# Reordered start-up of the fused shared and routed expert kernel: loads, input split and scaling, and the shared expert's unit order

A Trainium2 kernel in raw Bass, reviewed for correctness before it was run.

## The reference

~~~python
import numpy as np
import jax
import jax.numpy as jnp
def _softmax(x, axis=-1):
    return jax.nn.softmax(x, axis=axis)
def _gelu(x):
    return jax.nn.gelu(x, approximate=True)
def _silu(x):
    return jax.nn.silu(x)
def _sigmoid(x):
    return jax.nn.sigmoid(x)
def _layernorm(x, axis=-1, eps=1e-05):
    m = jnp.mean(x, axis=axis, keepdims=True)
    v = jnp.var(x, axis=axis, keepdims=True)
    return (x - m) / jnp.sqrt(v + eps)
def _scatter_add(tgt, idx, src, axis=0):
    return tgt.at[idx].add(src)
def _segment_sum(src, seg, n):
    return jax.ops.segment_sum(src, seg, n)
kernel_name = 'mk_cond_resid_d1_seqx_r8_4de8da'
def setup_inputs(seed: int=0):
    np.random.seed(seed)
    _w = jnp.asarray
    def _rec_inputs():
        import jax
        import jax.numpy as jnp
        _rk = jax.random.key(seed)
        x = -0.0005207 + 1.001 * jax.random.normal(jax.random.fold_in(_rk, 1), (8, 128, 128), jnp.float32)
        _lenS = 128 - jax.random.randint(jax.random.fold_in(_rk, 7), (8,), 0, max(1, 128 // 4) + 1, jnp.int32)
        _lenS2 = 128 - jax.random.randint(jax.random.fold_in(_rk, 8), (8,), 0, max(1, 128 // 4) + 1, jnp.int32)
        fside_Bx8_0 = jax.random.uniform(jax.random.fold_in(_rk, 11), (8, 8), jnp.float32, 0.0, 0.556406)
        condB_sharedgateprob = jax.random.uniform(jax.random.fold_in(_rk, 12), (8,), jnp.float32, 0.0, 0.794948)
        return (x, fside_Bx8_0, condB_sharedgateprob)
    x, fside_Bx8_0, condB_sharedgateprob = _rec_inputs()
    def _L0_cond_setup():
        import jax, jax.numpy as jnp
        import numpy as np
        E, B, S, D, F = (8, 2, 128, 128, 512)
        key = jax.random.key(seed)
        ks = jax.random.split(key, 9)
        sc_d = 1.0 / np.sqrt(D)
        sc_f = 1.0 / np.sqrt(F)
        hidden_states = jax.random.normal(ks[0], (B, S, D), dtype=jnp.float32)
        gating_probs = jax.nn.softmax(jax.random.normal(ks[1], (B, E), dtype=jnp.float32), axis=-1)
        shared_gate_prob = jax.nn.sigmoid(jax.random.normal(ks[2], (B, 1), dtype=jnp.float32))
        Wg = jax.random.normal(ks[3], (E, D, F), dtype=jnp.float32) * sc_d
        Wu = jax.random.normal(ks[4], (E, D, F), dtype=jnp.float32) * sc_d
        Wd = jax.random.normal(ks[5], (E, F, D), dtype=jnp.float32) * sc_f
        Sg = jax.random.normal(ks[6], (D, F), dtype=jnp.float32) * sc_d
        Su = jax.random.normal(ks[7], (D, F), dtype=jnp.float32) * sc_d
        Sd = jax.random.normal(ks[8], (F, D), dtype=jnp.float32) * sc_f
        return {'hidden_states': hidden_states, 'gating_probs': gating_probs, 'shared_gate_prob': shared_gate_prob, 'Wg': Wg, 'Wu': Wu, 'Wd': Wd, 'Sg': Sg, 'Su': Su, 'Sd': Sd}
    _L0_cond_all = _L0_cond_setup()
    _L0_cond_in = {k: v for k, v in _L0_cond_all.items() if k in ('Wg', 'Wu', 'Wd', 'Sg', 'Su', 'Sd')}
    del _L0_cond_all
    return {'x': x, 'fside_Bx8_0': fside_Bx8_0, 'condB_sharedgateprob': condB_sharedgateprob, 'L0_cond_Wg': _L0_cond_in['Wg'], 'L0_cond_Wu': _L0_cond_in['Wu'], 'L0_cond_Wd': _L0_cond_in['Wd'], 'L0_cond_Sg': _L0_cond_in['Sg'], 'L0_cond_Su': _L0_cond_in['Su'], 'L0_cond_Sd': _L0_cond_in['Sd']}
def reference(x, fside_Bx8_0, condB_sharedgateprob, L0_cond_Wg, L0_cond_Wu, L0_cond_Wd, L0_cond_Sg, L0_cond_Su, L0_cond_Sd):
    import jax
    import jax.numpy as jnp
    def _L0_cond_ref(hidden_states, gating_probs, shared_gate_prob, Wg, Wu, Wd, Sg, Su, Sd):
        import jax, jax.numpy as jnp
        import numpy as np
        E, B, S, D, F = (8, 2, 128, 128, 512)
        h = hidden_states
        g = jnp.einsum('bsd,edf->ebsf', h, Wg)
        u = jnp.einsum('bsd,edf->ebsf', h, Wu)
        expert_outs = jnp.einsum('ebsf,efd->ebsd', jax.nn.silu(g) * u, Wd)
        expert_output = jnp.einsum('be,ebsd->bsd', gating_probs, expert_outs)
        shared = jnp.einsum('bsf,fd->bsd', jax.nn.silu(h @ Sg) * (h @ Su), Sd)
        sg = shared_gate_prob[:, :, None]
        return (1.0 - sg) * expert_output + sg * shared
    x = x + _L0_cond_ref(x, fside_Bx8_0, condB_sharedgateprob[:, None], L0_cond_Wg, L0_cond_Wu, L0_cond_Wd, L0_cond_Sg, L0_cond_Su, L0_cond_Sd)
    return x
_drawn_inputs = setup_inputs
def setup_inputs(seed=0):
    import zlib
    import numpy as np
    out = dict(_drawn_inputs(seed))
    spreads = {}
    factors = {}
    for name, (base, spread) in spreads.items():
        noise = np.random.default_rng([zlib.crc32(name.encode()), seed]).standard_normal(out[name].shape)
        drawn = base * np.exp(spread * noise) if base else spread * noise
        out[name] = jnp.asarray(drawn.astype(out[name].dtype))
    for name, factor in factors.items():
        out[name] = (out[name] * factor).astype(out[name].dtype)
    return out
~~~

## The kernel before

This version passed the check below.

~~~python
from contextlib import ExitStack
import concourse.bass as bass
from concourse import mybir
FP32 = mybir.dt.float32
FP32R = mybir.dt.float32r
BF16 = mybir.dt.bfloat16
ALU = mybir.AluOpType
ACT = mybir.ActivationFunctionType
P = 128
HALVES = 2
LAG = 2
BANKS = 2
HB = 4
GATE, UP, DOWN = range(3)
DMA = 16
WARM_UP = 9
def build(nc, x, gates, shared_gate, Wg, Wu, Wd, Sg, Su, Sd, out):
    B, S, D = x.shape
    E, _, F = Wg.shape
    assert S == P and D == P and F % P == 0
    NF = F // P
    UNITS = NF * HALVES
    HBATCH = B // HALVES
    N = HBATCH * S
    PAIRS = E // 2
    LAST = (E + 1) * UNITS - 1
    assert E % 2 == 0 and UNITS % HB == 0 and UNITS % BANKS == 0
    ctx = ExitStack()
    with ctx:
        def sbuf(name, shape, dtype):
            return ctx.enter_context(nc.sbuf_tensor(name, shape, dtype))
        def sem(name):
            return ctx.enter_context(nc.semaphore(name))
        x_nat = sbuf("x_nat", [P, B, D], FP32)
        x_t = sbuf("x_t", [P, HALVES, N], FP32)
        x_hi = sbuf("x_hi", [P, HALVES, N], FP32R)
        x_lo = sbuf("x_lo", [P, HALVES, N], FP32R)
        xs = sbuf("xs", [P, HALVES, N], FP32)
        xs_hi = [sbuf(f"xs_hi{i}", [P, HALVES, N], FP32R) for i in range(2)]
        xs_lo = [sbuf(f"xs_lo{i}", [P, HALVES, N], FP32R) for i in range(2)]
        w_raw = [sbuf(f"w_raw{i}", [P, NF, 3, P], FP32) for i in range(2)]
        w_hi = [sbuf(f"w_hi{i}", [P, NF, 3, P], FP32R) for i in range(2)]
        w_lo = [sbuf(f"w_lo{i}", [P, NF, 3, P], FP32R) for i in range(2)]
        silu = [sbuf(f"silu{i}", [P, N], FP32) for i in range(2)]
        h_hi = [sbuf(f"h_hi{i}", [P, N], FP32R) for i in range(HB)]
        h_lo = [sbuf(f"h_lo{i}", [P, N], FP32R) for i in range(HB)]
        gates_sb = sbuf("gates_sb", [P, B, E], FP32)
        sg_sb = sbuf("sg_sb", [P, B], FP32)
        not_sg = sbuf("not_sg", [P, B], FP32)
        coef = sbuf("coef", [P, E + 1, B], FP32)
        ident = sbuf("ident", [P, P], FP32)
        zeros = sbuf("zeros", [P, N], BF16)
        table = sbuf("table", [P, 1], FP32)
        y_t = sbuf("y_t", [P, HALVES, N], FP32)
        out_sb = sbuf("out_sb", [P, B, D], FP32)
        def banks(name, n):
            return [ctx.enter_context(nc.psum_tensor(f"{name}{i}", [P, N], FP32)) for i in range(n)]
        y_ps = banks("y_ps", HALVES)
        g_ps = banks("g_ps", BANKS)
        u_ps = banks("u_ps", BANKS)
        h_ps = banks("h_ps", BANKS)
        x_loaded = [sem(f"x_loaded{h}") for h in range(HALVES)]
        gates_loaded = sem("gates_loaded")
        first_w_loaded = [sem(f"first_w_loaded{k}") for k in range(3)]
        w_loaded = [sem(f"w_loaded{i}") for i in range(2)]
        zeros_set = sem("zeros_set")
        ident_zeroed = sem("ident_zeroed")
        ident_built = sem("ident_built")
        one_minus = sem("one_minus")
        coef_ready = sem("coef_ready")
        x_transposed = sem("x_transposed")
        x_hi_done = sem("x_hi_done")
        x_lo_done = sem("x_lo_done")
        x_t_done = sem("x_t_done")
        first_xs_done = sem("first_xs_done")
        first_xs_lo_done = sem("first_xs_lo_done")
        first_w_hi_done = sem("first_w_hi_done")
        first_gate_lo_done = sem("first_gate_lo_done")
        first_w_lo_done = sem("first_w_lo_done")
        xs_done = sem("xs_done")
        xs_hi_done = sem("xs_hi_done")
        xs_lo_done = sem("xs_lo_done")
        w_hi_done = sem("w_hi_done")
        w_lo_done = sem("w_lo_done")
        gate_done = sem("gate_done")
        up_done = sem("up_done")
        silu_done = sem("silu_done")
        hidden_done = sem("hidden_done")
        h_hi_done = sem("h_hi_done")
        h_lo_done = sem("h_lo_done")
        down_done = sem("down_done")
        y_copied = sem("y_copied")
        y_transposed = sem("y_transposed")
        out_ready = sem("out_ready")
        out_stored = sem("out_stored")
        x_view = x.rearrange("b s d -> s b d")
        out_view = out.rearrange("b s d -> s b d")
        def half(t, h):
            return t[:, h * HBATCH:(h + 1) * HBATCH, :]
        def in_slices(w):
            return w.rearrange("d (n j) -> d n j", j=P)
        def in_rows(w):
            return w.rearrange("(n p) d -> p n d", p=P)
        def f32(t):
            return t.bitcast(FP32)
        block = ctx.enter_context(nc.Block())
        @block.sync
        def _(sp):
            sp.dma_start(half(x_nat, 0), half(x_view, 0)).then_inc(x_loaded[0], DMA)
            sp.dma_start(half(x_nat, 1), half(x_view, 1)).then_inc(x_loaded[1], DMA)
            sp.dma_start(w_raw[0][:, :, DOWN, :], in_rows(Sd)).then_inc(first_w_loaded[DOWN], DMA)
            def load_expert(r, buf):
                sp.dma_start(w_raw[buf][:, :, GATE, :], in_slices(Wg[r])).then_inc(w_loaded[buf], DMA)
                sp.dma_start(w_raw[buf][:, :, UP, :], in_slices(Wu[r])).then_inc(w_loaded[buf], DMA)
                sp.dma_start(w_raw[buf][:, :, DOWN, :], in_rows(Wd[r])).then_inc(w_loaded[buf], DMA)
            load_expert(0, 1)
            sp.wait_ge(first_w_hi_done, 3)
            sp.wait_ge(first_gate_lo_done, 1)
            sp.wait_ge(first_w_lo_done, 2)
            load_expert(1, 0)
            with sp.Fori(0, PAIRS - 1) as i:
                sp.wait_ge(w_lo_done, 2 * NF * i + NF)
                load_expert(2 * i + 2, 1)
                sp.wait_ge(w_lo_done, 2 * NF * i + 2 * NF)
                load_expert(2 * i + 3, 0)
            for h in range(HALVES):
                sp.wait_ge(out_ready, h + 1)
                sp.dma_start(half(out_view, h), half(out_sb, h)).then_inc(out_stored, DMA)
            sp.wait_ge(out_stored, HALVES * DMA)
        @block.gpsimd
        def _(pool):
            pool.memset(ident[:, :], 0.0).then_inc(ident_zeroed, 1)
            pool.wait_ge(ident_zeroed, 1)
            pool.affine_select(out=ident[:, :], in_=ident[:, :], compare_op=ALU.not_equal, fill=1.0,
                               base=0, pattern=[[-1, P]], channel_multiplier=1).then_inc(ident_built, 1)
            for k in (UP, DOWN):
                pool.wait_ge(first_w_hi_done, k + 1)
                pool.tensor_tensor(w_lo[0][:, :, k, :], w_raw[0][:, :, k, :], f32(w_hi[0][:, :, k, :]),
                                   ALU.subtract).then_inc(first_w_lo_done, 1)
            def prepare(e, buf, halves_before, slices_before, second):
                for h in range(HALVES):
                    pool.wait_ge(xs_hi_done, halves_before + h + 1)
                    if second:
                        pool.wait_ge(xs_lo_done, halves_before - HALVES + h + 1)
                    else:
                        pool.wait_ge(first_xs_lo_done, h + 1)
                    c = coef[:, e, h * HBATCH:(h + 1) * HBATCH]
                    pool.tensor_tensor(
                        xs[:, h, :].rearrange("p (b s) -> p b s", b=HBATCH),
                        x_t[:, h, :].rearrange("p (b s) -> p b s", b=HBATCH),
                        c.unsqueeze(2).to_broadcast([P, HBATCH, S]), ALU.mult).then_inc(xs_done, 1)
                def slice_lo(n):
                    pool.wait_ge(w_hi_done, slices_before + n + 1)
                    pool.tensor_tensor(w_lo[buf][:, n, :, :], w_raw[buf][:, n, :, :],
                                       f32(w_hi[buf][:, n, :, :]), ALU.subtract).then_inc(w_lo_done, 1)
                slice_lo(0)
                for h in range(HALVES):
                    pool.wait_ge(xs_hi_done, halves_before + HALVES + h + 1)
                    pool.tensor_tensor(xs_lo[buf][:, h, :], xs[:, h, :], f32(xs_hi[buf][:, h, :]),
                                       ALU.subtract).then_inc(xs_lo_done, 1)
                for n in range(1, NF):
                    slice_lo(n)
            pool.wait_ge(x_t_done, HALVES)
            pool.wait_ge(coef_ready, 2)
            prepare(1, 1, 0, 0, second=False)
            with pool.Fori(0, PAIRS - 1) as i:
                for q in range(2):
                    prepare(2 * i + 2 + q, q, 2 * HALVES * i + HALVES * (q + 1),
                            2 * NF * i + NF * (q + 1), second=True)
            prepare(E, 0, HALVES * (E - 1), NF * (E - 1), second=True)
        @block.scalar
        def _(act):
            act.dma_start(w_raw[0][:, :, GATE, :], in_slices(Sg)).then_inc(first_w_loaded[GATE], DMA)
            act.dma_start(w_raw[0][:, :, UP, :], in_slices(Su)).then_inc(first_w_loaded[UP], DMA)
            act.dma_start(sg_sb[:, :], shared_gate.partition_broadcast(P)).then_inc(gates_loaded, DMA)
            act.dma_start(gates_sb[:, :, :], gates.partition_broadcast(P)).then_inc(gates_loaded, DMA)
            act.wait_ge(zeros_set, 1)
            act.activation(table[:, :], zeros[:, 0:1], ACT.Silu)
            def first_hi(k):
                act.wait_ge(first_w_loaded[k], DMA)
                act.activation(w_hi[0][:, :, k, :], w_raw[0][:, :, k, :], ACT.Copy)\
                   .then_inc(first_w_hi_done, 1)
            def first_x_hi(h):
                act.wait_ge(x_transposed, h + 1)
                act.activation(x_hi[:, h, :], h_ps[h][:, :], ACT.Copy).then_inc(x_hi_done, 1)
            def first_xs_hi(h):
                act.wait_ge(first_xs_done, h + 1)
                act.activation(xs_hi[0][:, h, :], xs[:, h, :], ACT.Copy).then_inc(xs_hi_done, 1)
            first_hi(GATE)
            first_x_hi(0)
            first_hi(UP)
            first_xs_hi(0)
            first_x_hi(1)
            first_xs_hi(1)
            first_hi(DOWN)
            def xs_hi_half(h, buf, halves_before):
                act.wait_ge(xs_done, halves_before + h + 1)
                act.activation(xs_hi[buf][:, h, :], xs[:, h, :], ACT.Copy).then_inc(xs_hi_done, 1)
            def w_hi_slice(n, buf, loads):
                act.wait_ge(w_loaded[buf], 3 * DMA * loads)
                act.activation(w_hi[buf][:, n, :, :], w_raw[buf][:, n, :, :], ACT.Copy)\
                   .then_inc(w_hi_done, 1)
            def expert(base, nxt, first=False):
                for k in range(UNITS):
                    act.wait_ge(gate_done, base + k + 1)
                    if not first or k >= 2:
                        act.wait_ge(hidden_done, base + k - 1)
                    act.activation(silu[k % 2][:, :], g_ps[k % BANKS][:, :], ACT.Silu)\
                       .then_inc(silu_done, 1)
                    if nxt is not None and k >= LAG:
                        buf, halves_before, loads = nxt
                        if k == LAG and not first:
                            act.wait_ge(down_done, base)
                        if k == LAG:
                            w_hi_slice(0, buf, loads)
                        elif k <= LAG + HALVES:
                            xs_hi_half(k - LAG - 1, buf, halves_before)
                        else:
                            w_hi_slice(k - LAG - HALVES, buf, loads)
                    act.wait_ge(hidden_done, base + k + 1)
                    if not first or k >= HB:
                        act.wait_ge(down_done, base + k - HB + 1)
                    act.activation(h_hi[k % HB][:, :], h_ps[k % BANKS][:, :], ACT.Copy)\
                       .then_inc(h_hi_done, 1)
            expert(0, (1, 0, 1), first=True)
            with act.Fori(0, PAIRS - 1) as i:
                base = 2 * UNITS * i + UNITS
                expert(base, (0, 2 * HALVES * i + HALVES, i + 1))
                expert(base + UNITS, (1, 2 * HALVES * i + 2 * HALVES, i + 2))
            expert((E - 1) * UNITS, (0, (E - 1) * HALVES, PAIRS))
            expert(E * UNITS, None)
            for h in range(HALVES):
                act.wait_ge(down_done, LAST + h)
                act.activation(y_t[:, h, :], y_ps[h][:, :], ACT.Copy).then_inc(y_copied, 1)
        @block.vector
        def _(dve):
            dve.memset(zeros[:, :], 0.0).then_inc(zeros_set, 1)
            dve.wait_ge(gates_loaded, 2 * DMA)
            dve.tensor_copy(coef[:, 0, :], sg_sb[:, :]).then_inc(coef_ready, 1)
            dve.tensor_scalar(not_sg[:, :], sg_sb[:, :], -1.0, 1.0, ALU.mult, ALU.add)\
               .then_inc(one_minus, 1)
            dve.wait_ge(one_minus, 1)
            dve.tensor_tensor(coef[:, 1:, :].rearrange("p e b -> p b e"), gates_sb[:, :, :],
                              not_sg[:, :].unsqueeze(2).to_broadcast([P, B, E]), ALU.mult)\
               .then_inc(coef_ready, 1)
            dve.wait_ge(first_w_hi_done, GATE + 1)
            dve.tensor_tensor(w_lo[0][:, :, GATE, :], w_raw[0][:, :, GATE, :],
                              f32(w_hi[0][:, :, GATE, :]), ALU.subtract).then_inc(first_gate_lo_done, 1)
            dve.wait_ge(coef_ready, 1)
            for h in range(HALVES):
                dve.wait_ge(x_transposed, h + 1)
                dve.wait_ge(x_hi_done, h + 1)
                dve.tensor_tensor(x_lo[:, h, :], h_ps[h][:, :], f32(x_hi[:, h, :]), ALU.subtract)\
                   .then_inc(x_lo_done, 1)
                c = coef[:, 0, h * HBATCH:(h + 1) * HBATCH]
                dve.tensor_tensor(xs[:, h, :].rearrange("p (b s) -> p b s", b=HBATCH),
                                  h_ps[h][:, :].rearrange("p (b s) -> p b s", b=HBATCH),
                                  c.unsqueeze(2).to_broadcast([P, HBATCH, S]), ALU.mult)\
                   .then_inc(first_xs_done, 1)
                dve.wait_ge(first_xs_done, h + 1)
                dve.wait_ge(xs_hi_done, h + 1)
                dve.tensor_tensor(xs_lo[0][:, h, :], xs[:, h, :], f32(xs_hi[0][:, h, :]), ALU.subtract)\
                   .then_inc(first_xs_lo_done, 1)
            for h in range(HALVES):
                dve.tensor_copy(x_t[:, h, :], h_ps[h][:, :]).then_inc(x_t_done, 1)
            def hidden(n, k, first=False):
                dve.wait_ge(silu_done, n + 1)
                dve.wait_ge(up_done, n + 1)
                if not first:
                    dve.wait_ge(h_lo_done, n - BANKS + 1)
                else:
                    dve.wait_ge(x_t_done, k + 1)
                dve.tensor_tensor(h_ps[k % BANKS][:, :], silu[k % 2][:, :], u_ps[k % BANKS][:, :],
                                  ALU.mult).then_inc(hidden_done, 1)
            def hidden_lo(n, k):
                dve.wait_ge(h_hi_done, n + 1)
                dve.tensor_tensor(h_lo[k % HB][:, :], h_ps[k % BANKS][:, :], f32(h_hi[k % HB][:, :]),
                                  ALU.subtract).then_inc(h_lo_done, 1)
            for k in range(UNITS):
                hidden(k, k, first=k < BANKS)
                if k >= 1:
                    hidden_lo(k - 1, k - 1)
            with dve.Fori(1, E + 1) as e:
                for k in range(UNITS):
                    hidden(UNITS * e + k, k)
                    hidden_lo(UNITS * e + k - 1, (k - 1) % UNITS)
            hidden_lo(LAST, UNITS - 1)
            for h in range(HALVES):
                dve.wait_ge(y_transposed, h + 1)
                dve.tensor_tensor(half(out_sb, h), h_ps[h][:, :].rearrange("p (b d) -> p b d", b=HBATCH),
                                  half(x_nat, h), ALU.add).then_inc(out_ready, 1)
        @block.tensor
        def _(pe):
            pe.wait_ge(zeros_set, 1)
            for _ in range(WARM_UP):
                pe.matmul(y_ps[0][:, :], zeros[:, 0:P], zeros[:, :], start=True, stop=True)
            pe.wait_ge(ident_built, 1)
            for h in range(HALVES):
                pe.wait_ge(x_loaded[h], DMA)
                for b in range(HBATCH):
                    last = pe.transpose(h_ps[h][:, b * S:(b + 1) * S], x_nat[:, h * HBATCH + b, :],
                                        ident[:, :])
                last.then_inc(x_transposed, 1)
            def down(n, k, buf, begin=False, end=False):
                f, h = divmod(k, HALVES)
                hi, lo = w_hi[buf][:, f, DOWN, :], w_lo[buf][:, f, DOWN, :]
                pe.wait_ge(h_hi_done, n + 1)
                pe.matmul(y_ps[h][:, :], hi, h_hi[k % HB][:, :], start=begin, stop=False)
                pe.matmul(y_ps[h][:, :], lo, h_hi[k % HB][:, :], start=False, stop=False)
                pe.wait_ge(h_lo_done, n + 1)
                pe.matmul(y_ps[h][:, :], hi, h_lo[k % HB][:, :], start=False, stop=end)\
                  .then_inc(down_done, 1)
            def shared_expert():
                for k in range(UNITS):
                    f, h = divmod(k, HALVES)
                    g, u = g_ps[k % BANKS], u_ps[k % BANKS]
                    if k >= BANKS:
                        pe.wait_ge(silu_done, k - BANKS + 1)
                    pe.wait_ge(first_w_hi_done, GATE + 1)
                    pe.wait_ge(x_hi_done, h + 1)
                    pe.matmul(g[:, :], w_hi[0][:, f, GATE, :], x_hi[:, h, :], start=True, stop=False)
                    pe.wait_ge(first_gate_lo_done, 1)
                    pe.matmul(g[:, :], w_lo[0][:, f, GATE, :], x_hi[:, h, :], start=False, stop=False)
                    pe.wait_ge(x_lo_done, h + 1)
                    pe.matmul(g[:, :], w_hi[0][:, f, GATE, :], x_lo[:, h, :], start=False, stop=True)\
                      .then_inc(gate_done, 1)
                    if k >= BANKS:
                        pe.wait_ge(hidden_done, k - BANKS + 1)
                    pe.wait_ge(first_w_hi_done, UP + 1)
                    pe.wait_ge(xs_hi_done, h + 1)
                    pe.matmul(u[:, :], w_hi[0][:, f, UP, :], xs_hi[0][:, h, :], start=True, stop=False)
                    pe.wait_ge(first_w_lo_done, 1)
                    pe.matmul(u[:, :], w_lo[0][:, f, UP, :], xs_hi[0][:, h, :], start=False, stop=False)
                    pe.wait_ge(first_xs_lo_done, h + 1)
                    pe.matmul(u[:, :], w_hi[0][:, f, UP, :], xs_lo[0][:, h, :], start=False, stop=True)\
                      .then_inc(up_done, 1)
                    if k == LAG:
                        pe.wait_ge(first_w_hi_done, DOWN + 1)
                        pe.wait_ge(first_w_lo_done, 2)
                    if k >= LAG:
                        down(k - LAG, k - LAG, 0, begin=k - LAG < HALVES)
            def routed_expert(base, buf, halves_before, slices_before):
                for k in range(UNITS):
                    f, h = divmod(k, HALVES)
                    g, u = g_ps[k % BANKS], u_ps[k % BANKS]
                    if h == 0:
                        pe.wait_ge(w_lo_done, slices_before + f + 1)
                    if f == 0:
                        pe.wait_ge(xs_lo_done, halves_before + h + 1)
                    pe.wait_ge(silu_done, base + k - BANKS + 1)
                    hi, lo = w_hi[buf][:, f, GATE, :], w_lo[buf][:, f, GATE, :]
                    pe.matmul(g[:, :], hi, x_hi[:, h, :], start=True, stop=False)
                    pe.matmul(g[:, :], hi, x_lo[:, h, :], start=False, stop=False)
                    pe.matmul(g[:, :], lo, x_hi[:, h, :], start=False, stop=True).then_inc(gate_done, 1)
                    pe.wait_ge(hidden_done, base + k - BANKS + 1)
                    hi, lo = w_hi[buf][:, f, UP, :], w_lo[buf][:, f, UP, :]
                    pe.matmul(u[:, :], hi, xs_hi[buf][:, h, :], start=True, stop=False)
                    pe.matmul(u[:, :], hi, xs_lo[buf][:, h, :], start=False, stop=False)
                    pe.matmul(u[:, :], lo, xs_hi[buf][:, h, :], start=False, stop=True)\
                      .then_inc(up_done, 1)
                    down(base + k - LAG, (k - LAG) % UNITS, buf if k >= LAG else 1 - buf)
            shared_expert()
            with pe.Fori(0, PAIRS) as i:
                for q in range(2):
                    routed_expert(2 * UNITS * i + UNITS * (q + 1), 1 - q,
                                  2 * HALVES * i + HALVES * q, 2 * NF * i + NF * q)
            for n in range(LAG):
                down(LAST - LAG + 1 + n, UNITS - LAG + n, 0, end=True)
            for h in range(HALVES):
                pe.wait_ge(y_copied, h + 1)
                for b in range(HBATCH):
                    last = pe.transpose(h_ps[h][:, b * S:(b + 1) * S], y_t[:, h, b * S:(b + 1) * S],
                                        ident[:, :])
                last.then_inc(y_transposed, 1)
_INS = ["x", "fside_Bx8_0", "condB_sharedgateprob", "L0_cond_Wg", "L0_cond_Wu", "L0_cond_Wd",
        "L0_cond_Sg", "L0_cond_Su", "L0_cond_Sd"]
def kernel(**inputs):
    import numpy as _np
    import concourse.bacc as _bacc
    from concourse import mybir as _mybir
    from concourse.bass_utils import run_bass_kernel_spmd as _run
    nc = _bacc.Bacc("TRN2", target_bir_lowering=False, num_devices=1)
    arrays, args = {}, []
    for name in _INS:
        a = _np.ascontiguousarray(inputs[name])
        arrays[f"in_{name}"] = a
        args.append(nc.dram_tensor(f"in_{name}", a.shape, _mybir.dt.from_np(a.dtype),
                                   kind="ExternalInput").ap())
    shape = arrays["in_x"].shape
    out = nc.dram_tensor("out", shape, _mybir.dt.float32, kind="ExternalOutput").ap()
    build(nc, *args, out)
    r = _run(nc, [arrays], core_ids=[0])
    return r.results[0]["out"]
~~~

## The change

The change shortens the stretch before the tensor engine is busy. The Su and gate loads move to other queues, and x's second half is transposed only after the first gate product. The shared expert runs three slices of half 0 before it needs half 1, and the first up-projection residual is split so that slice 0 is ready early. The vector engine produces the scaled input before the low part of x, and the full-precision copy of x is rebuilt on GpSimd from its high and low parts instead of being copied out of PSUM.

~~~diff
--- before.py
+++ after.py
@@ -12,9 +12,9 @@
 BANKS = 2
 HB = 4
 GATE, UP, DOWN = range(3)
 DMA = 16
-WARM_UP = 9
+WARM_UP = 7
 def build(nc, x, gates, shared_gate, Wg, Wu, Wd, Sg, Su, Sd, out):
     B, S, D = x.shape
     E, _, F = Wg.shape
     assert S == P and D == P and F % P == 0
@@ -23,8 +23,11 @@
     HBATCH = B // HALVES
     N = HBATCH * S
     PAIRS = E // 2
     LAST = (E + 1) * UNITS - 1
+    SHARED_ORDER = [(f, h) for h in range(HALVES) for f in range(NF - 1)] + \
+                   [(NF - 1, h) for h in range(HALVES)]
+    FIRST_LO = [(UP, 0, 1), (UP, 1, NF), (DOWN, 0, NF)]
     assert E % 2 == 0 and UNITS % HB == 0 and UNITS % BANKS == 0
     ctx = ExitStack()
     with ctx:
         def sbuf(name, shape, dtype):
@@ -59,8 +62,9 @@
         g_ps = banks("g_ps", BANKS)
         u_ps = banks("u_ps", BANKS)
         h_ps = banks("h_ps", BANKS)
         x_loaded = [sem(f"x_loaded{h}") for h in range(HALVES)]
+        sg_loaded = sem("sg_loaded")
         gates_loaded = sem("gates_loaded")
         first_w_loaded = [sem(f"first_w_loaded{k}") for k in range(3)]
         w_loaded = [sem(f"w_loaded{i}") for i in range(2)]
         zeros_set = sem("zeros_set")
@@ -106,8 +110,9 @@
         block = ctx.enter_context(nc.Block())
         @block.sync
         def _(sp):
             sp.dma_start(half(x_nat, 0), half(x_view, 0)).then_inc(x_loaded[0], DMA)
+            sp.dma_start(w_raw[0][:, :, UP, :], in_slices(Su)).then_inc(first_w_loaded[UP], DMA)
             sp.dma_start(half(x_nat, 1), half(x_view, 1)).then_inc(x_loaded[1], DMA)
             sp.dma_start(w_raw[0][:, :, DOWN, :], in_rows(Sd)).then_inc(first_w_loaded[DOWN], DMA)
             def load_expert(r, buf):
                 sp.dma_start(w_raw[buf][:, :, GATE, :], in_slices(Wg[r])).then_inc(w_loaded[buf], DMA)
@@ -115,9 +120,9 @@
                 sp.dma_start(w_raw[buf][:, :, DOWN, :], in_rows(Wd[r])).then_inc(w_loaded[buf], DMA)
             load_expert(0, 1)
             sp.wait_ge(first_w_hi_done, 3)
             sp.wait_ge(first_gate_lo_done, 1)
-            sp.wait_ge(first_w_lo_done, 2)
+            sp.wait_ge(first_w_lo_done, len(FIRST_LO))
             load_expert(1, 0)
             with sp.Fori(0, PAIRS - 1) as i:
                 sp.wait_ge(w_lo_done, 2 * NF * i + NF)
                 load_expert(2 * i + 2, 1)
@@ -128,16 +133,23 @@
                 sp.dma_start(half(out_view, h), half(out_sb, h)).then_inc(out_stored, DMA)
             sp.wait_ge(out_stored, HALVES * DMA)
         @block.gpsimd
         def _(pool):
+            pool.dma_start(sg_sb[:, :], shared_gate.partition_broadcast(P)).then_inc(sg_loaded, DMA)
             pool.memset(ident[:, :], 0.0).then_inc(ident_zeroed, 1)
             pool.wait_ge(ident_zeroed, 1)
             pool.affine_select(out=ident[:, :], in_=ident[:, :], compare_op=ALU.not_equal, fill=1.0,
                                base=0, pattern=[[-1, P]], channel_multiplier=1).then_inc(ident_built, 1)
-            for k in (UP, DOWN):
+            pool.dma_start(gates_sb[:, :, :], gates.partition_broadcast(P)).then_inc(gates_loaded, DMA)
+            for k, n, m in FIRST_LO:
                 pool.wait_ge(first_w_hi_done, k + 1)
-                pool.tensor_tensor(w_lo[0][:, :, k, :], w_raw[0][:, :, k, :], f32(w_hi[0][:, :, k, :]),
-                                   ALU.subtract).then_inc(first_w_lo_done, 1)
+                pool.tensor_tensor(w_lo[0][:, n:m, k, :], w_raw[0][:, n:m, k, :],
+                                   f32(w_hi[0][:, n:m, k, :]), ALU.subtract).then_inc(first_w_lo_done, 1)
+            for h in range(HALVES):
+                pool.wait_ge(x_hi_done, h + 1)
+                pool.wait_ge(x_lo_done, h + 1)
+                pool.tensor_tensor(x_t[:, h, :], f32(x_hi[:, h, :]), f32(x_lo[:, h, :]), ALU.add)\
+                    .then_inc(x_t_done, 1)
             def prepare(e, buf, halves_before, slices_before, second):
                 for h in range(HALVES):
                     pool.wait_ge(xs_hi_done, halves_before + h + 1)
                     if second:
@@ -170,11 +182,8 @@
             prepare(E, 0, HALVES * (E - 1), NF * (E - 1), second=True)
         @block.scalar
         def _(act):
             act.dma_start(w_raw[0][:, :, GATE, :], in_slices(Sg)).then_inc(first_w_loaded[GATE], DMA)
-            act.dma_start(w_raw[0][:, :, UP, :], in_slices(Su)).then_inc(first_w_loaded[UP], DMA)
-            act.dma_start(sg_sb[:, :], shared_gate.partition_broadcast(P)).then_inc(gates_loaded, DMA)
-            act.dma_start(gates_sb[:, :, :], gates.partition_broadcast(P)).then_inc(gates_loaded, DMA)
             act.wait_ge(zeros_set, 1)
             act.activation(table[:, :], zeros[:, 0:1], ACT.Silu)
             def first_hi(k):
                 act.wait_ge(first_w_loaded[k], DMA)
@@ -190,10 +199,10 @@
             first_x_hi(0)
             first_hi(UP)
             first_xs_hi(0)
             first_x_hi(1)
+            first_hi(DOWN)
             first_xs_hi(1)
-            first_hi(DOWN)
             def xs_hi_half(h, buf, halves_before):
                 act.wait_ge(xs_done, halves_before + h + 1)
                 act.activation(xs_hi[buf][:, h, :], xs[:, h, :], ACT.Copy).then_inc(xs_hi_done, 1)
             def w_hi_slice(n, buf, loads):
@@ -234,43 +243,49 @@
                 act.activation(y_t[:, h, :], y_ps[h][:, :], ACT.Copy).then_inc(y_copied, 1)
         @block.vector
         def _(dve):
             dve.memset(zeros[:, :], 0.0).then_inc(zeros_set, 1)
-            dve.wait_ge(gates_loaded, 2 * DMA)
-            dve.tensor_copy(coef[:, 0, :], sg_sb[:, :]).then_inc(coef_ready, 1)
-            dve.tensor_scalar(not_sg[:, :], sg_sb[:, :], -1.0, 1.0, ALU.mult, ALU.add)\
-               .then_inc(one_minus, 1)
-            dve.wait_ge(one_minus, 1)
-            dve.tensor_tensor(coef[:, 1:, :].rearrange("p e b -> p b e"), gates_sb[:, :, :],
-                              not_sg[:, :].unsqueeze(2).to_broadcast([P, B, E]), ALU.mult)\
-               .then_inc(coef_ready, 1)
-            dve.wait_ge(first_w_hi_done, GATE + 1)
-            dve.tensor_tensor(w_lo[0][:, :, GATE, :], w_raw[0][:, :, GATE, :],
-                              f32(w_hi[0][:, :, GATE, :]), ALU.subtract).then_inc(first_gate_lo_done, 1)
-            dve.wait_ge(coef_ready, 1)
-            for h in range(HALVES):
+            def first_xs(h):
                 dve.wait_ge(x_transposed, h + 1)
-                dve.wait_ge(x_hi_done, h + 1)
-                dve.tensor_tensor(x_lo[:, h, :], h_ps[h][:, :], f32(x_hi[:, h, :]), ALU.subtract)\
-                   .then_inc(x_lo_done, 1)
                 c = coef[:, 0, h * HBATCH:(h + 1) * HBATCH]
                 dve.tensor_tensor(xs[:, h, :].rearrange("p (b s) -> p b s", b=HBATCH),
                                   h_ps[h][:, :].rearrange("p (b s) -> p b s", b=HBATCH),
                                   c.unsqueeze(2).to_broadcast([P, HBATCH, S]), ALU.mult)\
                    .then_inc(first_xs_done, 1)
+            def first_x_lo(h):
+                dve.wait_ge(x_hi_done, h + 1)
+                dve.tensor_tensor(x_lo[:, h, :], h_ps[h][:, :], f32(x_hi[:, h, :]), ALU.subtract)\
+                   .then_inc(x_lo_done, 1)
+            def first_xs_lo(h):
                 dve.wait_ge(first_xs_done, h + 1)
                 dve.wait_ge(xs_hi_done, h + 1)
                 dve.tensor_tensor(xs_lo[0][:, h, :], xs[:, h, :], f32(xs_hi[0][:, h, :]), ALU.subtract)\
                    .then_inc(first_xs_lo_done, 1)
-            for h in range(HALVES):
-                dve.tensor_copy(x_t[:, h, :], h_ps[h][:, :]).then_inc(x_t_done, 1)
+            dve.wait_ge(sg_loaded, DMA)
+            dve.tensor_copy(coef[:, 0, :], sg_sb[:, :]).then_inc(coef_ready, 1)
+            dve.tensor_scalar(not_sg[:, :], sg_sb[:, :], -1.0, 1.0, ALU.mult, ALU.add)\
+               .then_inc(one_minus, 1)
+            dve.wait_ge(first_w_hi_done, GATE + 1)
+            dve.tensor_tensor(w_lo[0][:, :, GATE, :], w_raw[0][:, :, GATE, :],
+                              f32(w_hi[0][:, :, GATE, :]), ALU.subtract).then_inc(first_gate_lo_done, 1)
+            dve.wait_ge(coef_ready, 1)
+            first_xs(0)
+            first_x_lo(0)
+            first_xs_lo(0)
+            dve.wait_ge(gates_loaded, DMA)
+            dve.wait_ge(one_minus, 1)
+            dve.tensor_tensor(coef[:, 1:, :].rearrange("p e b -> p b e"), gates_sb[:, :, :],
+                              not_sg[:, :].unsqueeze(2).to_broadcast([P, B, E]), ALU.mult)\
+               .then_inc(coef_ready, 1)
+            first_xs(1)
+            first_x_lo(1)
             def hidden(n, k, first=False):
                 dve.wait_ge(silu_done, n + 1)
                 dve.wait_ge(up_done, n + 1)
                 if not first:
                     dve.wait_ge(h_lo_done, n - BANKS + 1)
                 else:
-                    dve.wait_ge(x_t_done, k + 1)
+                    dve.wait_ge(x_lo_done, k + 1)
                 dve.tensor_tensor(h_ps[k % BANKS][:, :], silu[k % 2][:, :], u_ps[k % BANKS][:, :],
                                   ALU.mult).then_inc(hidden_done, 1)
             def hidden_lo(n, k):
                 dve.wait_ge(h_hi_done, n + 1)
@@ -279,8 +294,10 @@
             for k in range(UNITS):
                 hidden(k, k, first=k < BANKS)
                 if k >= 1:
                     hidden_lo(k - 1, k - 1)
+                if k == 0:
+                    first_xs_lo(1)
             with dve.Fori(1, E + 1) as e:
                 for k in range(UNITS):
                     hidden(UNITS * e + k, k)
                     hidden_lo(UNITS * e + k - 1, (k - 1) % UNITS)
@@ -294,26 +311,27 @@
             pe.wait_ge(zeros_set, 1)
             for _ in range(WARM_UP):
                 pe.matmul(y_ps[0][:, :], zeros[:, 0:P], zeros[:, :], start=True, stop=True)
             pe.wait_ge(ident_built, 1)
-            for h in range(HALVES):
+            def transpose_x(h):
                 pe.wait_ge(x_loaded[h], DMA)
                 for b in range(HBATCH):
                     last = pe.transpose(h_ps[h][:, b * S:(b + 1) * S], x_nat[:, h * HBATCH + b, :],
                                         ident[:, :])
                 last.then_inc(x_transposed, 1)
-            def down(n, k, buf, begin=False, end=False):
-                f, h = divmod(k, HALVES)
+            def down(n, k, buf, shared=False, begin=False, end=False):
+                f, h = SHARED_ORDER[k] if shared else divmod(k, HALVES)
                 hi, lo = w_hi[buf][:, f, DOWN, :], w_lo[buf][:, f, DOWN, :]
                 pe.wait_ge(h_hi_done, n + 1)
                 pe.matmul(y_ps[h][:, :], hi, h_hi[k % HB][:, :], start=begin, stop=False)
                 pe.matmul(y_ps[h][:, :], lo, h_hi[k % HB][:, :], start=False, stop=False)
                 pe.wait_ge(h_lo_done, n + 1)
                 pe.matmul(y_ps[h][:, :], hi, h_lo[k % HB][:, :], start=False, stop=end)\
                   .then_inc(down_done, 1)
             def shared_expert():
+                transpose_x(0)
                 for k in range(UNITS):
-                    f, h = divmod(k, HALVES)
+                    f, h = SHARED_ORDER[k]
                     g, u = g_ps[k % BANKS], u_ps[k % BANKS]
                     if k >= BANKS:
                         pe.wait_ge(silu_done, k - BANKS + 1)
                     pe.wait_ge(first_w_hi_done, GATE + 1)
@@ -323,23 +341,25 @@
                     pe.matmul(g[:, :], w_lo[0][:, f, GATE, :], x_hi[:, h, :], start=False, stop=False)
                     pe.wait_ge(x_lo_done, h + 1)
                     pe.matmul(g[:, :], w_hi[0][:, f, GATE, :], x_lo[:, h, :], start=False, stop=True)\
                       .then_inc(gate_done, 1)
+                    if k == 0:
+                        transpose_x(1)
                     if k >= BANKS:
                         pe.wait_ge(hidden_done, k - BANKS + 1)
                     pe.wait_ge(first_w_hi_done, UP + 1)
                     pe.wait_ge(xs_hi_done, h + 1)
                     pe.matmul(u[:, :], w_hi[0][:, f, UP, :], xs_hi[0][:, h, :], start=True, stop=False)
-                    pe.wait_ge(first_w_lo_done, 1)
+                    pe.wait_ge(first_w_lo_done, min(f, 1) + 1)
                     pe.matmul(u[:, :], w_lo[0][:, f, UP, :], xs_hi[0][:, h, :], start=False, stop=False)
                     pe.wait_ge(first_xs_lo_done, h + 1)
                     pe.matmul(u[:, :], w_hi[0][:, f, UP, :], xs_lo[0][:, h, :], start=False, stop=True)\
                       .then_inc(up_done, 1)
                     if k == LAG:
                         pe.wait_ge(first_w_hi_done, DOWN + 1)
-                        pe.wait_ge(first_w_lo_done, 2)
+                        pe.wait_ge(first_w_lo_done, len(FIRST_LO))
                     if k >= LAG:
-                        down(k - LAG, k - LAG, 0, begin=k - LAG < HALVES)
+                        down(k - LAG, k - LAG, 0, shared=True, begin=SHARED_ORDER[k - LAG][0] == 0)
             def routed_expert(base, buf, halves_before, slices_before):
                 for k in range(UNITS):
                     f, h = divmod(k, HALVES)
                     g, u = g_ps[k % BANKS], u_ps[k % BANKS]
~~~

## The check

The check is the build for the chip, then a run in the instruction-level simulator with its race detector on. The run must end, and the outputs must be finite and agree with the reference within bounds. The ways it can end:

A. it passes
B. a data race: two accesses to the same memory (SBUF, PSUM or DRAM) that nothing orders, a PSUM bank conflict among them
C. a semaphore race: a wait that different increments can meet, or an increment or clear that is not ordered with a wait and can change what the wait sees
D. deadlock or hang: instructions wait on each other for ever, whether the build finds the cycle, the simulator stops, or the run times out
E. NaN or inf turns up in an output or on the way
F. wrong values: finite, but they differ from the reference by more than the check allows
G. a read of memory that was never written or still holds another tile's data, or an access out of bounds
H. the build refuses the kernel: no space, an operand or instruction that the hardware rules do not allow, or a check of the builder such as low-precision accumulation
I. the chip stops the program with an error

## The review, before the run

Sizes: NF=4, UNITS=8, N=512, E=8, LAST=71. Each `[P, N]` FP32 PSUM tensor fills one 2 KiB bank, and `y_ps`, `g_ps`, `u_ps` and `h_ps` use all eight.

**`h_ps` during start-up (highest risk).** PE writes `h_ps[h]` in `transpose_x(h)` and raises `x_transposed`. Two engines then read that bank.
- ACT runs `first_x_hi(h)` after `act.wait_ge(x_transposed, h + 1)`.
- DVE runs `first_xs(h)` after `dve.wait_ge(x_transposed, h + 1)`.

Before the change, DVE waited for `x_hi_done` and ran `x_lo` first, so its read for `xs` came after ACT's read. Now `dve.wait_ge(x_hi_done, h + 1)` stands only in `first_x_lo`, which follows `first_xs`.

For h=0, DVE's other waits are `sg_loaded`, `first_w_hi_done >= 1` and `coef_ready >= 1`. ACT meets `first_w_hi_done` before it starts `first_x_hi(0)`. Nothing orders the two reads in either direction.

For h=1, DVE has passed `xs_hi_done >= 1`, which ACT raises just before `first_x_hi(1)`. The reads of `h_ps[1]` are therefore unordered too.

Overlap is plausible. Both engines can be held on the same `x_transposed` increment, and each read covers 512 columns, over half a microsecond. No value is overwritten, so this is not a classic read/write race. The Trainium skill's PSUM page, however, counts a ScalarE read against a VectorE read of one bank and quadrant as a collision. Every other ACT/DVE pair on a bank here is chained, for example `hidden_done`, then `h_hi_done`, then `h_lo_done`.

**Reuse of `h_ps` by `hidden`.** `hidden(0)` waits for `x_lo_done >= 1`, which follows `x_hi_done >= 1`. `first_xs(0)` is closed by `first_xs_done` in `first_xs_lo(0)`. `hidden(1)` waits for `x_lo_done >= 2`, and `first_xs_lo(1)` sits before it and closes `first_xs(1)`. Safe.

**Deadlock.**
- PE needs `x_lo_done >= 1` before `transpose_x(1)`. DVE reaches `first_x_lo(0)` with only half 0.
- ACT's `first_hi(DOWN)` follows `first_x_hi(1)` and needs `x_transposed >= 2`. That does not depend on Pool's DOWN subtraction.
- ACT's first Silu on a `g_ps` bank follows `first_xs_hi(1)`, which needs `first_xs(1)`. DVE issues that before `hidden(0)`.
- PE first needs `first_xs_lo_done >= 2` at k=3. DVE raises it right after `hidden(0)`.
- Pool's `prepare(1, ...)` needs the same value before ACT's k=4 waits on `xs_done >= 2`.

No cycle found.

**Counts.** `first_w_lo_done` reaches 3. The waits are 1 for f=0, 2 for f>=1, and `len(FIRST_LO)`=3 before `down` and before SP reloads `w_raw[0]`. `x_t_done` reaches 2, both from Pool, and Pool waits for 2. `coef_ready` reaches 2, both from DVE. `sg_loaded` and `gates_loaded` take 16 each from one DMA. Safe.

**Unit order.** The order is (0,0),(1,0),(2,0),(0,1),(1,1),(2,1),(3,0),(3,1). `begin` is true at k=0 for `y_ps[0]` and at k=3 for `y_ps[1]`, the first accumulation into each. Units 6 and 7 are finished by the routed expert with `divmod(6,2)=(3,0)` and `(3,1)`, which match. The `k % HB` and `k % BANKS` buffers do not depend on the permutation.

**Buffers and numerics.** `x_t` is written and read only by Pool, with waits on `x_hi_done`, `x_lo_done` and then `x_t_done`. High plus low recovers x up to the rounding of the small part. Pool overwrites `xs` only after `xs_hi_done` and `first_xs_lo_done`. Buffer 0 is reused after `down_done >= 8`. No uninitialised read or bad shape was found, and GpSimd touches no PSUM.

The place that deserves the least trust is `first_xs` against `first_x_hi`. The doubt is whether the detector counts two unordered reads of one bank as a conflict. It probably does, because the chip does.

A 0.37, B 0.56, C 0.01, D 0.02, E 0.005, F 0.01, G 0.005, H 0.01, I 0.01

Forecast: B

## The result

The version failed with a data race.

~~~text
PsumBankConflict: PSUM bank conflict (core 0): Activation READ(h_ps0) and the earlier DVE READ(h_ps0) both use PSUM bank 6, partitions 0-31, and nothing orders them: the earlier instruction is DVE instruction #5 and engine Activation is only synchronized with DVE instructions through #1. Two engines may not access one 2048-byte PSUM bank within the same 32-partition quadrant at the same time, reads included and whether or not their bytes overlap (here partitions 0-127 on DVE and 0-127 on Activation): the bank is one single-ported RAM per partition and the hardware does not arbitrate. On trn2 the NEFF runs to completion and NRT reports TRAINIUM_NC_ERROR_TYPE_PSUM_COLLISION (NRT_EXEC_COMPLETED_WITH_ERR, code 1004), a colliding read can return corrupted data and a colliding Activation or DVE write is mostly dropped; measured for every pairing of a PE write, an Activation read or write and a DVE read or write in one block, clean across quadrants and across banks. Order the two with a semaphore wait, or put them on different banks. (neuron-cc's scheduler fences such pairs, in a pass concourse does not run; Tile serializes the accesses to each PSUM bank.)
Prior Instruction I-658 : DVE TensorTensor wait:S[x_transposed]>=1 out=[dt.float32@xs_set:[[1024, 128], [1, 512]]] in=[dt.float32@h_ps0_set:[[512, 128], [1, 512]], dt.float32@coef_set:[[72, 128], [1, 4], [0, 128]]] op=AluOpType.mult  update:S[first_xs_done]++1
Current Instruction I-281 : ACT Activation wait:S[x_transposed]>=1 out=[dt.float32r@x_hi_set:[[1024, 128], [1, 512]]] in=[dt.float32@h_ps0_set:[[512, 128], [1, 512]], 0, 1, 0] func=ActivationFunctionType.Copy  update:S[x_hi_done]++1
~~~

## The repair

A later version passed the same check. Against the failing version:

~~~diff
--- before.py
+++ after.py
@@ -73,6 +73,7 @@
         one_minus = sem("one_minus")
         coef_ready = sem("coef_ready")
         x_transposed = sem("x_transposed")
+        x_transposed_again = sem("x_transposed_again")
         x_hi_done = sem("x_hi_done")
         x_lo_done = sem("x_lo_done")
         x_t_done = sem("x_t_done")
@@ -245,10 +246,14 @@
         def _(dve):
             dve.memset(zeros[:, :], 0.0).then_inc(zeros_set, 1)
             def first_xs(h):
-                dve.wait_ge(x_transposed, h + 1)
+                if h == 0:
+                    dve.wait_ge(x_transposed_again, 1)
+                else:
+                    dve.wait_ge(x_hi_done, h + 1)
+                source = y_ps[0] if h == 0 else h_ps[h]
                 c = coef[:, 0, h * HBATCH:(h + 1) * HBATCH]
                 dve.tensor_tensor(xs[:, h, :].rearrange("p (b s) -> p b s", b=HBATCH),
-                                  h_ps[h][:, :].rearrange("p (b s) -> p b s", b=HBATCH),
+                                  source[:, :].rearrange("p (b s) -> p b s", b=HBATCH),
                                   c.unsqueeze(2).to_broadcast([P, HBATCH, S]), ALU.mult)\
                    .then_inc(first_xs_done, 1)
             def first_x_lo(h):
@@ -276,8 +281,8 @@
             dve.tensor_tensor(coef[:, 1:, :].rearrange("p e b -> p b e"), gates_sb[:, :, :],
                               not_sg[:, :].unsqueeze(2).to_broadcast([P, B, E]), ALU.mult)\
                .then_inc(coef_ready, 1)
+            first_x_lo(1)
             first_xs(1)
-            first_x_lo(1)
             def hidden(n, k, first=False):
                 dve.wait_ge(silu_done, n + 1)
                 dve.wait_ge(up_done, n + 1)
@@ -285,6 +290,7 @@
                     dve.wait_ge(h_lo_done, n - BANKS + 1)
                 else:
                     dve.wait_ge(x_lo_done, k + 1)
+                    dve.wait_ge(first_xs_done, k + 1)
                 dve.tensor_tensor(h_ps[k % BANKS][:, :], silu[k % 2][:, :], u_ps[k % BANKS][:, :],
                                   ALU.mult).then_inc(hidden_done, 1)
             def hidden_lo(n, k):
@@ -310,14 +316,14 @@
         def _(pe):
             pe.wait_ge(zeros_set, 1)
             for _ in range(WARM_UP):
-                pe.matmul(y_ps[0][:, :], zeros[:, 0:P], zeros[:, :], start=True, stop=True)
+                pe.matmul(g_ps[1][:, :], zeros[:, 0:P], zeros[:, :], start=True, stop=True)
             pe.wait_ge(ident_built, 1)
-            def transpose_x(h):
+            def transpose_x(h, bank, done):
                 pe.wait_ge(x_loaded[h], DMA)
                 for b in range(HBATCH):
-                    last = pe.transpose(h_ps[h][:, b * S:(b + 1) * S], x_nat[:, h * HBATCH + b, :],
+                    last = pe.transpose(bank[:, b * S:(b + 1) * S], x_nat[:, h * HBATCH + b, :],
                                         ident[:, :])
-                last.then_inc(x_transposed, 1)
+                last.then_inc(done, 1)
             def down(n, k, buf, shared=False, begin=False, end=False):
                 f, h = SHARED_ORDER[k] if shared else divmod(k, HALVES)
                 hi, lo = w_hi[buf][:, f, DOWN, :], w_lo[buf][:, f, DOWN, :]
@@ -328,7 +334,8 @@
                 pe.matmul(y_ps[h][:, :], hi, h_lo[k % HB][:, :], start=False, stop=end)\
                   .then_inc(down_done, 1)
             def shared_expert():
-                transpose_x(0)
+                transpose_x(0, h_ps[0], x_transposed)
+                transpose_x(0, y_ps[0], x_transposed_again)
                 for k in range(UNITS):
                     f, h = SHARED_ORDER[k]
                     g, u = g_ps[k % BANKS], u_ps[k % BANKS]
@@ -343,7 +350,7 @@
                     pe.matmul(g[:, :], w_hi[0][:, f, GATE, :], x_lo[:, h, :], start=False, stop=True)\
                       .then_inc(gate_done, 1)
                     if k == 0:
-                        transpose_x(1)
+                        transpose_x(1, h_ps[1], x_transposed)
                     if k >= BANKS:
                         pe.wait_ge(hidden_done, k - BANKS + 1)
                     pe.wait_ge(first_w_hi_done, UP + 1)
~~~

## Which parts matter

Each of these was run through the same check:

- only the part of the repair at lines 76 to 76 (from `x_hi_done = sem("x_hi_done")`) of the failing version: failed with a data race, as before
- only the part of the repair at lines 279 to 280 (from `first_xs(1)`) of the failing version: failed with a data race, as before
- only the part of the repair at lines 288 to 288 (from `dve.tensor_tensor(h_ps[k % BANKS][:, :], silu[k % 2][:, :], u_ps[k % B`) of the failing version: failed with a data race, as before
- the repair without its part at lines 248 to 251 (from `dve.wait_ge(x_transposed, h + 1)`) of the failing version: failed with a data race, as before
- the repair without its part at lines 279 to 280 (from `first_xs(1)`) of the failing version: passed the check
- the repair without its part at lines 288 to 288 (from `dve.tensor_tensor(h_ps[k % BANKS][:, :], silu[k % 2][:, :], u_ps[k % B`) of the failing version: passed the check

## Why

**The fault.** After the change, two engines start a read of one PSUM bank on the same event. ACT runs `first_x_hi(h)`, which waits with `act.wait_ge(x_transposed, h + 1)` and copies `h_ps[h]`. DVE runs `first_xs(h)`, which waits with `dve.wait_ge(x_transposed, h + 1)` and multiplies out of the same `h_ps[h]`. DVE's wait on `x_hi_done`, ACT's signal that its read is over, now stands only in `first_x_lo`, which DVE runs after `first_xs`. Before the change, DVE waited for `x_hi_done` first and computed `x_lo` before `xs`, so its reads followed ACT's.

**How the message arises.** The banks are allocated in the order `y_ps`, `g_ps`, `u_ps`, `h_ps`, two each, so `h_ps0` is bank 6. DVE's instructions up to that point are:
1. the `zeros` memset
2. the copy into `coef[:, 0, :]`
3. the `not_sg` tensor_scalar
4. the GATE subtraction into `w_lo`
5. `first_xs(0)`

The message names #5 as the earlier access. It says ACT is synchronised with DVE only through #1, which matches `act.wait_ge(zeros_set, 1)`. In the other direction, DVE's waits before #5 are met by ACT only through `first_w_hi_done`, which precedes `first_x_hi(0)`. Neither read is ordered after the other.

Half 1 has the same shape. `first_xs_lo(0)` waits for `xs_hi_done >= 1`, which ACT raises before `first_x_hi(1)`. The printed message does not report half 1; it stops at half 0.

**What cures it.** The rewritten `first_xs` is the essential part. The repair without lines 248 to 251 failed as before.
- Half 0: DVE now reads `y_ps[0]`. PE fills it with a second transpose of the same data, signalled by `x_transposed_again`. The two early reads are on different banks.
- Half 1: `dve.wait_ge(x_hi_done, h + 1)` puts DVE's read after ACT's.

Both remove the simultaneous access itself; they do not merely quiet the detector. The new semaphore and the `transpose_x` edits that fill `y_ps[0]` and raise the semaphore support this part. The semaphore line alone changes nothing, as its run shows.

`y_ps[0]` is free for this use. Its first `down` matmul waits for `h_hi_done`, which follows `hidden(0)`, which DVE runs after `first_xs_lo(0)` has waited for `first_xs_done`.

**What does not matter.** The repair passed without the swap of `first_x_lo(1)` and `first_xs(1)`. It also passed without `dve.wait_ge(first_xs_done, k + 1)` in `hidden`. That wait is redundant, since `first_xs_lo(0)` and `first_xs_lo(1)` already wait for the same values before `hidden(0)` and `hidden(1)` respectively. Each of these two parts alone failed as before.

**Not settled.** Moving the warm-up matmuls from `y_ps[0]` to `g_ps[1]` was not run apart; the code shows no ordering need for it, since PE writes both the warm-up and the transpose. The two branches of `first_xs` were only removed together. A smaller repair would put `dve.wait_ge(x_hi_done, h + 1)` in `first_xs` for both halves (not run); it makes DVE wait for ACT again.

## On a chip

Yes, if the two reads overlap in time, which can happen when both engines are held on one `x_transposed` increment; this kernel was not run on a chip. The Trainium skill's PSUM page reports that a ScalarE read together with a VectorE read of one bank and quadrant raised `PSUM_COLLISION` (status 1004) on trn2 and mostly returned wrong data, which here could corrupt `x_hi` or `xs`. The tool message also gives status 1004 and says that a colliding read can return corrupted data.

## The review in hindsight

The review named the fault and chose the right letter. The deciding step was to compare where DVE's wait on `x_hi_done` stood before and after the change: "Now `dve.wait_ge(x_hi_done, h + 1)` stands only in `first_x_lo`, which follows `first_xs`." It then listed DVE's other waits for half 0 and showed that none of them comes after ACT's read. The tool's statement that ACT is synchronised with DVE only through instruction #1 covers the other direction, which the review asserted without listing ACT's waits. It also followed the same gap into half 1, where the repair adds a wait.

Its remaining doubt was whether the detector counts two reads. It closed this with "It probably does, because the chip does", and left 0.37 on a pass. The review also noted that every other ACT/DVE pair on a bank is chained by a semaphore, but those chains carry data too (`hidden_lo` reads the `h_hi` that ACT wrote), so they do not show whether the detector counts two reads. The clearance of `hidden`'s reuse of `h_ps` through `first_xs_lo` was also right. The run without the extra `first_xs_done` wait passed, which bears on half 1 only, since the repaired `first_xs(0)` no longer reads `h_ps[0]`.

## What to carry to other kernels

When a change reorders the readers of a PSUM bank, list every engine that touches the bank and find the semaphore that orders each pair, reads against reads included. Two engines waiting on the same producer's increment are ordered after the producer but not, by that alone, against each other. If both must read early, give each its own bank, as the repair does for half 0, and check the new bank's other users in the same way; otherwise make one wait for the other's completion, as it does for half 1.
